# A change to a kernel

A Trainium2 kernel in raw Bass. Each change is traced through the code before it is run; then its result is given, and at the end why.

## The kernel

This version passes the check below. Parts that the changes do not touch are left out, as marked.

~~~python
from contextlib import ExitStack
import concourse.bass as bass
from concourse import mybir
ALU = mybir.AluOpType
ACT = mybir.ActivationFunctionType
AX = mybir.AxisListType
F32 = mybir.dt.float32
F32R = mybir.dt.float32r
U32 = mybir.dt.uint32
P = 128
BLK = 512
TPB = BLK // P
EPS = 1e-5
def build_kernel(nc, d, out):
    S, D = d["L0_attn_h_t"].shape[1:]
    NT = S // P
    NB = S // BLK
    C = d["L0_attn_W_DQ"].shape[1]
    H = d["L0_attn_W_QR"].shape[1] // C
# ... lines 20 to 22 left out
    SCALE = float(DK + C) ** -0.5
    assert D == P and DK == P and NT == 16 and H == 8 and C == 32
    ctx = ExitStack()
    with ctx:
        def sb(name, shape, dt=F32):
            return ctx.enter_context(nc.sbuf_tensor(name, shape, dt))
        def sem(name):
            return ctx.enter_context(nc.semaphore(name))
        ps = ctx.enter_context(nc.psum_tensor("ps", [P, 8, BLK], F32))
        X = sb("X", [P, NT, D])
        ident = sb("ident", [P, P])
        ones_row = sb("ones_row", [1, P])
        mhalf = sb("mhalf", [P, TPB])
        E = d["L0_ffn_gate_w"].shape[0]
        BN = d["L0_ffn_down_w"].shape[1]
        A = d["L1_attn_W_anchor"].shape[0]
        H1 = d["L1_attn_W_out"].shape[1] // A
        HP = H1 // 2
        M1 = d["L1_ffn_w_g"].shape[2]
        CH = E * M1 // P
# ... lines 43 to 47 left out
        up0_b = sb("up0_b", [E, D])
        emb = sb("emb", [P, 2 * HP, D])
        anchor = sb("anchor", [A, A])
# ... lines 51 to 59 stand in the diff
        mv = sb("mv", [P, 2, TPB, 2])
        rstd = sb("rstd", [P, 2, TPB])
        vare = sb("vare", [P, 2, TPB])
        ua = sb("ua", [P, NT, H * C])
        ld_l0, ld_l1a, ld_l1f = sem("ld_l0"), sem("ld_l1a"), sem("ld_l1f")
        attn = ctx.enter_context(ExitStack())
        def sb(name, shape, dt=F32, stack=attn):
            return stack.enter_context(nc.sbuf_tensor(name, shape, dt))
# ... lines 68 to 78 left out
        def sb(name, shape, dt=F32, stack=folding):
            return stack.enter_context(nc.sbuf_tensor(name, shape, dt))
# ... lines 81 to 98 left out
        hn = sb("hn", [P, 2, TPB, D])
        hT = sb("hT", [P, 2, BLK])
# ... lines 101 to 120 left out
        with nc.Block() as block:
            @block.sync
            def _(sp):
                x_v = d["L0_attn_h_t"].rearrange("a (t p) d -> p (a t) d", p=P)
                for b in range(NB):
                    sp.dma_start(X[:, b * TPB:(b + 1) * TPB, :], x_v[:, b * TPB:(b + 1) * TPB, :]).then_inc(ld_x[b], 16)
                for r in (0, BN):
                    sp.dma_start(down0[r:r + BN, :, :], d["L0_ffn_down_w"].rearrange("e c d -> c e d")).then_inc(ld_l0, 16)
                    with nc.allow_non_contiguous_dma("8 x 64 words"):
                        sp.dma_start(down0_b[r:r + BN, :], d["L0_ffn_down_b"].rearrange("e c -> c e")).then_inc(ld_l0, 16)
                sp.dma_start(gate0[:, :], d["L0_ffn_gate_w"]).then_inc(ld_l0, 16)
                sp.dma_start(up0[:, :, :], d["L0_ffn_up_w"].rearrange("e d c -> d e c")).then_inc(ld_l0, 16)
                sp.dma_start(up0_b[:, :], d["L0_ffn_up_b"]).then_inc(ld_l0, 16)
                sp.dma_start(emb[:, :, :], d["L1_attn_W_emb"].rearrange("(t p) d -> p t d", p=P)).then_inc(ld_l1a, 16)
# ... lines 135 to 144 stand in the diff
            @block.scalar
            def _(act):
                def load(dst, src):
# ... lines 148 to 201 left out
            def _(pool):
# ... lines 203 to 236 left out
            def _(dve):
# ... lines 238 to 264 left out
                for b in range(NB):
# ... lines 266 to 276 left out
                    cols = slice(b * BLK, (b + 1) * BLK)
# ... lines 278 to 284 left out
            def _(pe):
# ... lines 286 to 337 left out
        def sb(name, shape, dt=F32):
            return attn.enter_context(nc.sbuf_tensor(name, shape, dt))
# ... lines 340 to 368 left out
        with nc.Block() as block:
            @block.gpsimd
            def _(pool):
                def weights(h):
                    for part, w in enumerate((wa_hi, wa_lo)):
                        pool.tensor_copy(w_head[:, part, :], w[:, bass.ds(h, 1), :].rearrange("p a c -> p (a c)")).then_inc(s_wh, 1)
                def low(g, b4):
                    pool.wait_ge(s_phi, g + 1)
                    pool.tensor_tensor(p_lo[:, b4, :], p32[:, b4 % 2, :], p_hi[:, b4, :].bitcast(F32),
                                       ALU.subtract).then_inc(s_plo_pool, 1)
                def head(h):
                    for k in range(NB):
                        for p in ON_POOL:
                            low(PAIRS * (4 * h + k) + p, p % 4)
                        if k == 1:
                            pool.wait_ge(s_qps, 4 * h + 4)
                            weights(h + 1)
                weights(0)
                head(0)
                with pool.Fori(1, H) as h:
                    head(h)
            @block.tensor
            def _(pe):
                def query(n, k, head):
                    bank = 7 - k % 2
                    pe.wait_ge(s_wh, 2 * (head + 1))
                    cols = cq[:, k * BLK:(k + 1) * BLK]
# ... lines 396 to 408 left out
                def shift(n, k):
                    bank = 6 + k % 2
# ... lines 411 to 441 left out
                def head(h, h0):
                    for k in range(NB):
                        n = 4 * h + k
                        for slot in range(PAIRS):
# ... lines 446 to 455 left out
                            for j in range(2):
                                cols = slice((2 * slot + j) * P, (2 * slot + j + 1) * P)
# ... lines 458 to 488 left out
            def _(act):
# ... lines 490 to 503 left out
                def head(h, h0):
                    for k in range(NB):
                        n = 4 * h + k
                        for slot in range(PAIRS):
# ... lines 508 to 526 left out
                            act.activation(p32[:, slot % 2, :], sc_ps[slot % 2].rearrange("p a n -> p (a n)"), ACT.Exp,
                                           scale=SCALE).then_inc(s_exp, 1)
# ... lines 529 to 542 left out
            def _(dve):
# ... lines 544 to 590 left out
                normalise(NBLK - 2, 2, H - 1)
                normalise(NBLK - 1, 3, H - 1)
        attn.close()
# ... lines 594 to 610 stand in the diff
                for i in range(TPB):
                    dve.bn_stats(stats[:, b % 2, i, :], X[:, TPB * b + i, :]).then_inc(s["st"], 1)
                for i in range(TPB):
                    dve.wait_ge(s["st"], TPB * b + i + 1)
                    dve.bn_aggr(mv[:, b % 2, i, :], stats[:, b % 2, i, :]).then_inc(s["mv"], 1)
            def on_gpsimd(pool, b):
# ... lines 617 to 619 left out
                pool.tensor_scalar(vare[:, b % 2, :], mv[:, b % 2, :, 1], EPS, None, ALU.add).then_inc(s["ve"], 1)
                pool.wait_ge(s["ve"], b + 1)
                pool.tensor_tensor(rstd[:, b % 2, :], vare[:, b % 2, :], mhalf[:, :], ALU.pow).then_inc(s["rstd"], 1)
            def on_vector(dve, b):
                dve.wait_ge(s["rstd"], b + 1)
                for i in range(TPB):
                    t = TPB * b + i
                    dve.tensor_scalar(hn[:, t, :], X[:, t, :], mv[:, b % 2, i, 0:1], rstd[:, b % 2, i:i + 1],
                                      ALU.subtract, ALU.mult).then_inc(s["hn"], 1)
            def on_tensor(pe, b, bank):
                pe.wait_ge(s["hn"], TPB * (b + 1))
                for i in range(TPB):
                    last = pe.transpose(ps[:, bank, i * P:(i + 1) * P], hn[:, TPB * b + i, :], ident[:, :])
# ... lines 633 to 644 stand in the diff
                pool.memset(anchors2[:, :], 0.0).then_inc(s_c2, 1)
                pool.wait_ge(s_c2, 1)
                pool.memset(mean_col[:, :], 1.0 / S).then_inc(s_c2, 1)
                pool.wait_ge(s_c2, 2)
                pool.iota(iota8[:, :], [[1, E]], base=0, channel_multiplier=0,
                          allow_small_or_imprecise_dtypes=True).then_inc(s_c2, 1)
# ... lines 651 to 656 stand in the diff
                    if b >= 1:
                        pe.wait_ge(s_uaT, 2 * b)
                    for m in range(2):
                        for i in range(TPB):
                            last = pe.transpose(ps[:, m, i * P:(i + 1) * P], ua[:, TPB * b + i, m * P:(m + 1) * P], ident[:, :])
# ... lines 662 to 684 left out
                for half in range(2):
                    for q in range(4):
                        hp = 4 * half + q
                        last = pe.matmul(ps[:, 4 + half, q * P:(q + 1) * P], emb[:, hp, :], anchors2[:, :], start=True, stop=True)
                    last.then_inc(s_wa_ps, 1)
                pe.wait_ge(ln0["hT"], 1)
                ln0_pe(pe, 1, 3)
# ... lines 692 to 698 stand in the diff
                        last = pe.matmul(ps[:, bank, q * P:(q + 1) * P], emb[rows, HP + h // 2, :], w_oT[rows, h // 2, :],
                                         start=True, stop=True)
                    last.then_inc(s_wv_ps, 1)
# ... lines 702 to 705 left out
            def _(act):
                def out_block(b):
                    for m in range(2):
                        act.wait_ge(s_uaT_ps, 2 * b + m + 1)
                        if b >= 1:
                            act.wait_ge(s_o_ps, b)
                        act.copy(uaT[:, m, :], ps[:, m, :]).then_inc(s_uaT, 1)
                out_block(0)
                out_block(1)
                act.wait_ge(s_an_ps, 1)
                act.wait_ge(s_c2, 1)
                act.copy(anchors2[0:A, 0:A], ps[0:A, 4, 0:A]).then_inc(s_an, 1)
                act.copy(anchors2[A:P, A:P], ps[0:A, 4, 0:A]).then_inc(s_an, 1)
                act.copy(gate0T[:, :], ps[:, 4, P:P + E]).then_inc(s_an, 1)
                act.wait_ge(s_an_ps, 2)
                for m in range(2):
                    act.copy(w_oT[:, 4 * m:4 * (m + 1), :], ps[:, 5 + m, :].rearrange("p (h n) -> p h n", h=4)).then_inc(s_an, 1)
                out_block(2)
                ln0_act(act, 0, 3)
# ... lines 725 to 731 stand in the diff
                    act.copy(w_v[:, bass.ds(8 * (r // 2) + r % 2, 4, step=2), :], ps[:, (6, 7, 4, 5)[r], :].rearrange("p (h n) -> p h n", h=4)).then_inc(s_wv, 1)
                ln0_act(act, 2, 3)
                ln0_act(act, 3, 3)
            @block.vector
            def _(dve):
                for b in range(NB):
                    dve.wait_ge(s_o_ps, b + 1)
                    xb = X[:, TPB * b:TPB * (b + 1), :]
# ... lines 740 to 748 stand in the diff
        g1 = sb("g1", [1, 8])
        coef = sb("coef", [P, 4, E])
# ... lines 751 to 759 left out
        sel_uT = sb("sel_uT", [P, D])
        hid0 = sb("hid0", [P, 2, BLK])
# ... lines 762 to 768 stand in the diff
            def _(pe):
                for t in range(NT):
                    last = pe.matmul(ps[:, 0, 0:1], hn[:, t, :], mean_col[:, :], start=(t == 0), stop=(t == NT - 1))
# ... lines 772 to 777 left out
                pe.wait_ge(s_sel, 2)
                pe.transpose(ps[:, 4, 0:P], sel_d[:, :], ident[:, :]).then_inc(s_selT_ps, 1)
                pe.wait_ge(s_sel, 4)
                pe.transpose(ps[:, 5, 0:P], sel_u[:, :], ident[:, :]).then_inc(s_selT_ps, 1)
                pe.wait_ge(s_selT, 2)
                for b in range(NB + 1):
                    if b < NB:
                        if b >= 2:
                            pe.wait_ge(s_h0, b - 1)
                        pe.matmul(ps[:, b % 2, :], sel_dT[:, :], hT[:, b * BLK:(b + 1) * BLK], start=True, stop=True).then_inc(s_h0_ps, 1)
                    if b >= 1:
                        pe.wait_ge(s_h0, b)
                        if b >= 2:
                            pe.wait_ge(s_x2, b - 1)
                        for i in range(TPB):
                            o = ps[:, 6, i * P:(i + 1) * P]
                            pe.matmul(o, hid0[:, (b - 1) % 2, i * P:(i + 1) * P], sel_uT[:, :], start=True, stop=False)
# ... lines 795 to 803 stand in the diff
                act.copy(pooled[:, :], ps[:, 0, 0:1]).then_inc(s_pooled, 1)
                act.wait_ge(s_gv, 1)
                act.activation(g8[:, EXPD, :], ps[0:1, 1, 0:E], ACT.Exp, bias=g1[:, 0:1], accum_out=g1[:, 1:2]).then_inc(s_ge, 1)
                act.wait_ge(s_cf_ps, 1)
                act.copy(coef[:, :, :], ps[:, 2, 0:4 * E].rearrange("p (a e) -> p a e", a=4)).then_inc(s_cfd, 1)
                act.copy(pick[0:BN, :], ps[0:BN, 2, 0:E]).then_inc(s_cfd, 1)
                act.copy(pick[BN:P, :], ps[BN:P, 2, E:2 * E]).then_inc(s_cfd, 1)
                act.wait_ge(s_cf_ps, 2)
                act.copy(gb[:, :], ps[0:E, 3, 0:P]).then_inc(s_cfd, 1)
                act.wait_ge(s_selT_ps, 1)
                act.copy(sel_dT[:, :], ps[:, 4, 0:P]).then_inc(s_selT, 1)
                act.wait_ge(s_selT_ps, 2)
                act.copy(sel_uT[:, :], ps[:, 5, 0:P]).then_inc(s_selT, 1)
                act.wait_ge(s_sel, 6)
                for b in range(NB):
                    act.wait_ge(s_h0_ps, b + 1)
                    if b >= 2:
# ... lines 821 to 829 stand in the diff
            def _(dve):
                done = [0]
# ... lines 832 to 862 left out
                dve.tensor_reduce(sel_b[:, :], tmp_b[:, :], AX.X, ALU.add).then_inc(s_sel, 1)
                for b in range(NB):
                    dve.wait_ge(s_y0_ps, b + 1)
# ... lines 866 to 924 stand in the diff
                    rows = slice((h % 2) * A, (h % 2 + 1) * A)
                    hp = h // 2
                    last = pe.matmul(ps[rows, hp // 4, (hp % 4) * P:(hp % 4 + 1) * P], yT[:, h * A:(h + 1) * A], w_v[:, h, :],
# ... lines 928 to 930 left out
                for b in range(NB):
                    if b >= 2:
                        pe.wait_ge(s_x3, b - 1)
                    for i in range(TPB):
                        o = ps[:, 2 + b % 2, i * P:(i + 1) * P]
                        for hp in range(HP):
                            pe.matmul(o, pT[:, hp, b * BLK + i * P:b * BLK + (i + 1) * P], zz[:, hp, :], start=(hp == 0), stop=False)
# ... lines 938 to 947 stand in the diff
                for t in range(NT + 2):
                    if t < NT:
# ... lines 950 to 976 stand in the diff
            @block.vector
            def _(dve):
                for t in range(NT + 1):
                    if t < NT:
                        sc = ps[:, 2 * (t % 2):2 * (t % 2) + 2, :].rearrange("p m (h a) -> p (m h) a", a=A)
                        dve.wait_ge(s_ls, t + 1)
                        dve.tensor_reduce(tmax[:, t % 2, :], sc, AX.X, ALU.max).then_inc(s_tm, 1)
# ... lines 984 to 1001 stand in the diff
                dve.tensor_scalar(asum[:, 2, :], asum[:, 1, :], FMAX, None, ALU.is_le).then_inc(s_as, 1)
                dve.wait_ge(s_as, 3)
                dve.scalar_tensor_tensor(out=asum[:, 3, :], in0=asum[:, 1, :], scalar=FMAX, in1=asum[:, 2, :],
                                         op0=ALU.min, op1=ALU.mult).then_inc(s_as, 1)
                dve.wait_ge(s_as, 4)
                dve.wait_ge(s_z_ps, 1)
                for m in range(2):
                    dve.tensor_tensor(zz[:, 4 * m:4 * (m + 1), :], ps[:, m, :].rearrange("p (h n) -> p h n", h=4),
                                      asum[:, 3, 4 * m:4 * (m + 1)].unsqueeze(2).to_broadcast([P, 4, D]), ALU.mult).then_inc(s_z, 1)
                for b in range(NB):
                    dve.wait_ge(s_o1_ps, b + 1)
                    xb = X[:, TPB * b:TPB * (b + 1), :]
# ... lines 1014 to 1019 stand in the diff
        sc1 = sb("sc1", [P, NT, E])
        top1 = sb("top1", [P, NT, E])
        idx1 = sb("idx1", [P, NT, E], U32)
        idf1 = sb("idf1", [P, NT, E])
        pd = sb("pd", [P, 4, NT])
        eq = sb("eq", [P, 4, NT, E])
        gw = sb("gw", [P, NT, E])
        gT = sb("gT", [40, S], F32R)
        gTf = sb("gTf", [E, S])
        spread_f = sb("spread_f", [40, E, M1])
        spread = sb("spread", [40, E, M1], F32R)
# ... lines 1031 to 1040 stand in the diff
                pool.memset(spread_f[:, :, :], 1.0).then_inc(s_sp, 1)
                pool.wait_ge(s_sp, 1)
                for n, r in enumerate((0, 32)):
                    v = spread_f[r:r + (32 if r == 0 else E), :, :]
                    pool.affine_select(out=v, in_=v, compare_op=ALU.is_equal, fill=0.0, base=0,
                                       pattern=[[-1, E], [0, M1]], channel_multiplier=1).then_inc(s_sp, 1)
                    pool.wait_ge(s_sp, 2 + n)
# ... lines 1048 to 1105 stand in the diff
                def step(ins):
                    ins.then_inc(s_d1, 1)
                    done[0] += 1
                    dve.wait_ge(s_d1, done[0])
# ... lines 1110 to 1123 left out
                for k, p in ((0, 3), (1, 2)):
                    step(dve.tensor_tensor(eq[:, k, :, :], io, idf1[:, :, k:k + 1].to_broadcast([P, NT, E]), ALU.is_equal))
                    step(dve.tensor_tensor(eq[:, 2 + k, :, :], eq[:, k, :, :], pd[:, p, :].unsqueeze(2).to_broadcast([P, NT, E]), ALU.mult))
                step(dve.tensor_tensor(gw[:, :, :], eq[:, 2, :, :], eq[:, 3, :, :], ALU.add))
                for b in range(NB):
                    cols = slice(b * BLK, (b + 1) * BLK)
# ... lines 1130 to 1136 stand in the diff
                        dve.wait_ge(s_hid, n - 1)
                    dve.tensor_tensor(prod[:, n % 2, :], ps[:, 2 + n % 2, :], act_g[:, n % 2, :], ALU.mult).then_inc(s_pr1, 1)
# ... lines 1139 to 1151 stand in the diff
                for b in range(NB):
                    sp.wait_ge(s_x4, b + 1)
                    sp.dma_start(out_v[:, TPB * b:TPB * (b + 1), :], X[:, TPB * b:TPB * (b + 1), :]).then_inc(s_out, 16)
                sp.wait_ge(s_out, 16 * NB)
# ... lines 1156 to 1173 left out
    for i, (shape, dtype) in enumerate(_OUTS):
# ... lines 1175 to 1180 left out
~~~

## The check

Each version is built for the chip and then run in the instruction-level simulator with its race detector on. The run must end, and the outputs must be finite and agree with the reference within bounds. A version can fail by a data race, a semaphore race, a deadlock, NaN or inf, wrong values, a read of memory that it has not written, or a refusal by the build. The simulator fills memory that was never written with NaN and refuses most reads of bytes that still belong to an earlier tile.

## Change 1, to the kernel above

~~~diff
--- before.py
+++ after.py
@@ -51,9 +51,6 @@
         w_out = sb("w_out", [P, H1 * A])
         b_out = sb("b_out", [1, D])
         gate1 = sb("gate1", [P, E])
-        w_g = sb("w_g", [P, E, M1])
-        w_u = sb("w_u", [P, E, M1])
-        w_d = sb("w_d", [P, CH, D])
         g_w = sb("g_w", [P, 2, D])
         g_b = sb("g_b", [1, D])
         stats = sb("stats", [P, 2, TPB, 6])
@@ -135,10 +132,6 @@
                 sp.dma_start(anchor[:, :], d["L1_attn_W_anchor"]).then_inc(ld_l1a, 16)
                 sp.dma_start(w_out[:, :], d["L1_attn_W_out"]).then_inc(ld_l1a, 16)
                 sp.dma_start(b_out[:, :], d["L1_attn_b_out"].rearrange("(a n) -> a n", a=1)).then_inc(ld_l1a, 16)
-                sp.dma_start(gate1[:, :], d["L1_ffn_w_gate"]).then_inc(ld_l1f, 16)
-                sp.dma_start(w_g[:, :, :], d["L1_ffn_w_g"].rearrange("e d m -> d e m")).then_inc(ld_l1f, 16)
-                sp.dma_start(w_u[:, :, :], d["L1_ffn_w_u"].rearrange("e d m -> d e m")).then_inc(ld_l1f, 16)
-                sp.dma_start(w_d[:, :, :], d["L1_ffn_w_d"].rearrange("e m d -> (e m) d").rearrange("(c p) d -> p c d", p=P)).then_inc(ld_l1f, 16)
                 sp.wait_ge(s_sqe, NB)
                 sp.dma_start(sq_dram.ap().rearrange("(h s) -> h s", h=H + 1), sq[:, :].bitcast(F32)).then_inc(s_sqd, 16)
                 sp.wait_ge(s_sqd, 16)
@@ -594,17 +587,28 @@
         def sb(name, shape, dt=F32):
             return ctx.enter_context(nc.sbuf_tensor(name, shape, dt))
         hn = sb("hn_rows", [P, NT, D])
-        hT = sb("hT_cols", [P, S])
+        hT_hi = sb("hT_hi", [P, S], F32R)
+        hT_lo = sb("hT_lo", [P, S], F32R)
         uaT = sb("uaT", [P, 2, BLK])
         anchors2 = sb("anchors2", [P, P])
-        w_a = sb("w_a", [P, H1 * A])
+        w_a_hi = sb("w_a_hi", [P, H1 * A], F32R)
+        w_a_lo = sb("w_a_lo", [P, H1 * A], F32R)
+        w_hi = [sb(f"w_hi{n}", [P, E * M1], F32R) for n in range(3)]
+        w_lo = [sb(f"w_lo{n}", [P, E * M1], F32R) for n in range(3)]
+        gate1_hi = sb("gate1_hi", [P, E], F32R)
+        gate1_lo = sb("gate1_lo", [P, E], F32R)
         w_oT = sb("w_oT", [P, HP, D])
         w_v = sb("w_v", [P, H1, D])
         gate0T = sb("gate0T", [P, E])
         mean_col = sb("mean_col", [P, 1])
         iota8 = sb("iota8", [P, E])
-        def layernorm(tag, wait_x):
-            names = ("st", "mv", "ve", "rstd", "hn", "ps", "hT")
+        early = ctx.enter_context(ExitStack())
+        def sb(name, shape, dt=F32):
+            return early.enter_context(nc.sbuf_tensor(name, shape, dt))
+        hT = sb("hT_whole", [P, S])
+        w_raw = [sb(f"w_raw{n}", [P, E * M1]) for n in range(3)]
+        def layernorm(tag, wait_x, whole):
+            names = ("st", "mv", "ve", "rstd", "hn", "ps", "hT", "lo")
             s = {n: sem(f"s_{tag}_{n}") for n in names}
             def on_vector_stats(dve, b):
                 wait_x(dve, b)
@@ -633,12 +637,17 @@
                 last.then_inc(s["ps"], 1)
             def on_scalar(act, b, bank):
                 act.wait_ge(s["ps"], b + 1)
-                act.copy(hT[:, b * BLK:(b + 1) * BLK], ps[:, bank, :]).then_inc(s["hT"], 1)
-            return s, on_vector_stats, on_gpsimd, on_vector, on_tensor, on_scalar
+                act.copy((hT if whole else hT_hi)[:, b * BLK:(b + 1) * BLK], ps[:, bank, :]).then_inc(s["hT"], 1)
+            def on_vector_lo(dve, b, bank):
+                cols = slice(b * BLK, (b + 1) * BLK)
+                dve.wait_ge(s["hT"], b + 1)
+                dve.tensor_tensor(hT_lo[:, cols], ps[:, bank, :], hT_hi[:, cols].bitcast(F32), ALU.subtract).then_inc(s["lo"], 1)
+            return s, on_vector_stats, on_gpsimd, on_vector, on_tensor, on_scalar, on_vector_lo
         s_uaT_ps, s_uaT, s_o_ps, s_x1 = sem("s_uaT_ps"), sem("s_uaT"), sem("s_o_ps"), sem("s_x1")
         s_c2, s_an_ps, s_an, s_wa_ps, s_wa2 = sem("s_c2"), sem("s_an_ps"), sem("s_an"), sem("s_wa_ps"), sem("s_wa2")
         s_wv_ps, s_wv, s_g0_ps, s_g0 = sem("s_wv_ps"), sem("s_wv"), sem("s_g0_ps"), sem("s_g0")
-        ln0, ln0_stats, ln0_pool, ln0_norm, ln0_pe, ln0_act = layernorm("ln0", lambda dve, b: dve.wait_ge(s_x1, b + 1))
+        ln0, ln0_stats, ln0_pool, ln0_norm, ln0_pe, ln0_act, _ = layernorm("ln0", lambda dve, b: dve.wait_ge(s_x1, b + 1), True)
+        s_wsp, s_wa_lo = sem("s_wsp"), sem("s_wa_lo")
         with nc.Block() as block:
             @block.gpsimd
             def _(pool):
@@ -651,6 +660,14 @@
                 pool.wait_ge(s_c2, 3)
                 for b in range(NB):
                     ln0_pool(pool, b)
+            @block.sync
+            def _(sp):
+                for n, name in enumerate(("w_g", "w_u")):
+                    sp.dma_start(w_raw[n][:, :].rearrange("p (e m) -> p e m", e=E),
+                                 d[f"L1_ffn_{name}"].rearrange("e d m -> d e m")).then_inc(ld_l1f, 16)
+                sp.dma_start(w_raw[2][:, :].rearrange("p (c n) -> p c n", c=CH),
+                             d["L1_ffn_w_d"].rearrange("e m d -> (e m) d").rearrange("(c p) d -> p c d", p=P)).then_inc(ld_l1f, 16)
+                sp.dma_start(gate1[:, :], d["L1_ffn_w_gate"]).then_inc(ld_l1f, 16)
             @block.tensor
             def _(pe):
                 def out_block(b):
@@ -692,7 +709,7 @@
                 for r in range(4):
                     bank = (6, 7, 4, 5)[r]
                     if r >= 2:
-                        pe.wait_ge(s_wa2, r - 1)
+                        pe.wait_ge(s_wa_lo, r - 1)
                     for q in range(4):
                         h = 8 * (r // 2) + 2 * q + r % 2
                         rows = slice((h % 2) * A, (h % 2 + 1) * A)
@@ -725,7 +742,7 @@
                 out_block(3)
                 for m in range(2):
                     act.wait_ge(s_wa_ps, m + 1)
-                    act.copy(w_a[:, m * BLK:(m + 1) * BLK], ps[:, 4 + m, :]).then_inc(s_wa2, 1)
+                    act.copy(w_a_hi[:, m * BLK:(m + 1) * BLK], ps[:, 4 + m, :]).then_inc(s_wa2, 1)
                 ln0_act(act, 1, 3)
                 for r in range(4):
                     act.wait_ge(s_wv_ps, r + 1)
@@ -740,9 +757,10 @@
                     dve.tensor_tensor(xb, ps[:, 2, :].rearrange("p (i n) -> p i n", i=TPB), xb, ALU.add).then_inc(s_x1, 1)
                     ln0_stats(dve, b)
                     ln0_norm(dve, b)
-        picks = ctx.enter_context(ExitStack())
-        def sb(name, shape, dt=F32):
-            return picks.enter_context(nc.sbuf_tensor(name, shape, dt))
+                for m in range(2):
+                    cols = slice(m * BLK, (m + 1) * BLK)
+                    dve.wait_ge(s_wa2, m + 1)
+                    dve.tensor_tensor(w_a_lo[:, cols], ps[:, 4 + m, :], w_a_hi[:, cols].bitcast(F32), ALU.subtract).then_inc(s_wa_lo, 1)
         pooled = sb("pooled", [P, 1])
         g8 = sb("g8", [1, 12, E])
         gi = sb("gi", [1, E], U32)
@@ -762,7 +780,7 @@
         s_pool_ps, s_pooled, s_lg, s_gv, s_ge = sem("s_pool_ps"), sem("s_pooled"), sem("s_lg"), sem("s_gv"), sem("s_ge")
         s_cf_ps, s_cfd, s_sel, s_selT_ps, s_selT = sem("s_cf_ps"), sem("s_cfd"), sem("s_sel"), sem("s_selT_ps"), sem("s_selT")
         s_h0_ps, s_h0, s_y0_ps, s_x2 = sem("s_h0_ps"), sem("s_h0"), sem("s_y0_ps"), sem("s_x2")
-        ln1, ln1_stats, ln1_pool, ln1_norm, ln1_pe, ln1_act = layernorm("ln1", lambda dve, b: dve.wait_ge(s_x2, b + 1))
+        ln1, ln1_stats, ln1_pool, ln1_norm, ln1_pe, ln1_act, ln1_lo = layernorm("ln1", lambda dve, b: dve.wait_ge(s_x2, b + 1), False)
         LOGIT, EXPD, PROB, TOP, IDX, OH0, OH1, CW0, CW1, GW = range(10)
         with nc.Block() as block:
             @block.tensor
@@ -795,9 +813,9 @@
                             last = pe.matmul(o, gb[:, :], up0_b[:, :], start=False, stop=True)
                         last.then_inc(s_y0_ps, 1)
                 for b in range(NB):
-                    if b >= 1:
-                        pe.wait_ge(ln1["hT"], b)
-                    ln1_pe(pe, b, 7)
+                    if b >= 2:
+                        pe.wait_ge(ln1["lo"], b - 1)
+                    ln1_pe(pe, b, 4 + b % 2)
             @block.scalar
             def _(act):
                 act.wait_ge(s_pool_ps, 1)
@@ -821,9 +839,15 @@
                         act.wait_ge(s_y0_ps, b - 1)
                     act.activation(hid0[:, b % 2, :], ps[:, b % 2, :], ACT.Gelu, bias=sel_b[:, :]).then_inc(s_h0, 1)
                 for b in range(NB):
-                    ln1_act(act, b, 7)
+                    ln1_act(act, b, 4 + b % 2)
             @block.gpsimd
             def _(pool):
+                pool.wait_ge(ld_l1f, 16 * 4)
+                for n, (hi, lo, raw) in enumerate(((gate1_hi, gate1_lo, gate1), *zip(w_hi, w_lo, w_raw))):
+                    pool.tensor_copy(hi[:, :], raw[:, :]).then_inc(s_wsp, 1)
+                    pool.wait_ge(s_wsp, 2 * n + 1)
+                    pool.tensor_tensor(lo[:, :], raw[:, :], hi[:, :].bitcast(F32), ALU.subtract).then_inc(s_wsp, 1)
+                    pool.wait_ge(s_wsp, 2 * n + 2)
                 for b in range(NB):
                     ln1_pool(pool, b)
             @block.vector
@@ -866,59 +890,55 @@
                     xb = X[:, TPB * b:TPB * (b + 1), :]
                     dve.tensor_tensor(xb, ps[:, 6, :].rearrange("p (i n) -> p i n", i=TPB), xb, ALU.add).then_inc(s_x2, 1)
                     ln1_stats(dve, b)
-                    if b == 0:
-                        dve.wait_ge(s_h0_ps, NB)
                     ln1_norm(dve, b)
-        picks.close()
+                    if b >= 1:
+                        ln1_lo(dve, b - 1, 4 + (b - 1) % 2)
+                ln1_lo(dve, NB - 1, 4 + (NB - 1) % 2)
+        early.close()
         late = ctx.enter_context(ExitStack())
         def sb(name, shape, dt=F32):
             return late.enter_context(nc.sbuf_tensor(name, shape, dt))
         pT = sb("pT", [P, HP, S])
-        cen = sb("cen", [P, 2, H1, A])
-        prb = sb("prb", [P, 2, H1, A])
+        cen = emb[:, :, :].rearrange("p (b t) d -> p b (t d)", b=2).rearrange("p b (h a) -> p b h a", a=A)
+        prb = ua[:, 0:NT // 2, :].rearrange("p (b t) d -> p b (t d)", b=2).rearrange("p b (h a) -> p b h a", a=A)
         nrm = sb("nrm", [P, 3, H1, A])
         tmax = sb("tmax", [P, 2, H1])
         tsum = sb("tsum", [P, 2, H1])
         trec = sb("trec", [P, 2, H1])
-        ones_col = sb("ones_col", [P, 1])
-        yT = sb("yT", [P, H1 * A])
-        zz = sb("zz", [P, HP, D])
+        yT, zz = w_out, w_oT
         asum = sb("asum", [P, 4, HP])
+        apart = sb("apart", [P, HP, NT])
         SCALE1 = float(A) ** -0.5
         FMAX = 3.4028234663852886e38
         s_ls, s_tm, s_cen, s_pr = sem("s_ls"), sem("s_tm"), sem("s_cen"), sem("s_pr")
         s_ts, s_tr, s_nr, s_y_ps, s_pT_ps, s_pT = sem("s_ts"), sem("s_tr"), sem("s_nr"), sem("s_y_ps"), sem("s_pT_ps"), sem("s_pT")
         s_yT, s_as, s_z_ps, s_z, s_o1_ps, s_x3, s_oc = sem("s_yT"), sem("s_as"), sem("s_z_ps"), sem("s_z"), sem("s_o1_ps"), sem("s_x3"), sem("s_oc")
-        ln2, ln2_stats, ln2_pool, ln2_norm, ln2_pe, ln2_act = layernorm("ln2", lambda dve, b: dve.wait_ge(s_x3, b + 1))
+        ln2, ln2_stats, ln2_pool, ln2_norm, ln2_pe, ln2_act, ln2_lo = layernorm("ln2", lambda dve, b: dve.wait_ge(s_x3, b + 1), False)
         with nc.Block() as block:
             @block.tensor
             def _(pe):
-                pe.wait_ge(s_oc, 1)
                 for t in range(NT + 2):
                     if t < NT:
                         if t >= 2:
                             pe.wait_ge(s_cen, t - 1)
-                        for m in range(2):
-                            last = pe.matmul(ps[:, 2 * (t % 2) + m, :], hT[:, t * P:(t + 1) * P], w_a[:, m * BLK:(m + 1) * BLK],
-                                             start=True, stop=True)
+                        for x, (h_part, w_part) in enumerate(((hT_hi, w_a_hi), (hT_hi, w_a_lo), (hT_lo, w_a_hi))):
+                            for m in range(2):
+                                last = pe.matmul(ps[:, 2 * (t % 2) + m, :], h_part[:, t * P:(t + 1) * P],
+                                                 w_part[:, m * BLK:(m + 1) * BLK], start=(x == 0), stop=(x == 2))
                         last.then_inc(s_ls, 1)
                     if t >= 2:
                         u = t - 2
                         pe.wait_ge(s_nr, u + 1)
                         pu = nrm[:, u % 3, :, :].rearrange("p h a -> p (h a)")
                         for m in range(2):
-                            if 2 * u + m >= 1:
-                                pe.wait_ge(s_pT, 2 * u + m)
+                            if u >= 1:
+                                pe.wait_ge(s_pT, HP * (u - 1) + 4 * (m + 1))
                             for q in range(4):
                                 c0 = (4 * m + q) * P
-                                last = pe.transpose(ps[:, 6, q * P:(q + 1) * P], pu[:, c0:c0 + P], ident[:, :])
+                                last = pe.transpose(ps[:, 6 + m, q * P:(q + 1) * P], pu[:, c0:c0 + P], ident[:, :])
                             last.then_inc(s_pT_ps, 1)
-                            pe.matmul(ps[:, 4 + m, :], hn[:, u, :], pu[:, m * BLK:(m + 1) * BLK], start=(u == 0),
-                                      stop=(u == NT - 1))
-                            for q in range(4):
-                                hp = 4 * m + q
-                                last = pe.matmul(ps[:, 7, hp:hp + 1], pu[:, hp * P:(hp + 1) * P], ones_col[:, :],
-                                                 start=(u == 0 and hp == 0), stop=(u == NT - 1), skip_group_check=True)
+                            last = pe.matmul(ps[:, 4 + m, :], hn[:, u, :], pu[:, m * BLK:(m + 1) * BLK], start=(u == 0),
+                                             stop=(u == NT - 1))
                         last.then_inc(s_y_ps, 1)
                 pe.wait_ge(s_yT, 2)
                 for h in range(H1):
@@ -938,10 +958,10 @@
                         last = pe.matmul(o, ones_row[:, :], b_out[:, :], start=False, stop=True)
                     last.then_inc(s_o1_ps, 1)
                     if b >= 1:
-                        if b >= 2:
-                            pe.wait_ge(ln2["hT"], b - 1)
-                        ln2_pe(pe, b - 1, 5)
-                pe.wait_ge(ln2["hT"], 3)
+                        if b >= 3:
+                            pe.wait_ge(ln2["lo"], b - 2)
+                        ln2_pe(pe, b - 1, 4 + (b - 1) % 2)
+                pe.wait_ge(ln2["lo"], 2)
                 ln2_pe(pe, 3, 5)
             @block.scalar
             def _(act):
@@ -950,27 +970,26 @@
                         act.wait_ge(s_cen, t + 1)
                         if t >= 2:
                             act.wait_ge(s_nr, t - 1)
-                        act.activation(prb[:, t % 2, :, :], cen[:, t % 2, :, :], ACT.Exp, scale=SCALE1).then_inc(s_pr, 1)
+                        act.activation(prb[:, t % 2], cen[:, t % 2], ACT.Exp, scale=SCALE1).then_inc(s_pr, 1)
                     if t >= 2:
                         u = t - 2
                         for m in range(2):
                             act.wait_ge(s_pT_ps, 2 * u + m + 1)
-                            act.copy(pT[:, 4 * m:4 * (m + 1), u * P:(u + 1) * P],
-                                     ps[:, 6, :].rearrange("p (h s) -> p h s", h=4)).then_inc(s_pT, 1)
+                            for q in range(4):
+                                act.activation(pT[:, 4 * m + q, u * P:(u + 1) * P], ps[:, 6 + m, q * P:(q + 1) * P],
+                                               ACT.Copy, accum_out=apart[:, 4 * m + q, u:u + 1]).then_inc(s_pT, 1)
                 act.wait_ge(s_y_ps, NT)
                 for m in range(2):
                     act.copy(yT[:, m * BLK:(m + 1) * BLK], ps[:, 4 + m, :]).then_inc(s_yT, 1)
                 for b in range(NB):
-                    ln2_act(act, b, 5)
+                    ln2_act(act, b, 4 + b % 2)
             @block.gpsimd
             def _(pool):
-                pool.memset(ones_col[:, :], 1.0).then_inc(s_oc, 1)
-                pool.wait_ge(s_oc, 1)
                 for t in range(NT):
                     pool.wait_ge(s_tr, t + 1)
                     if t >= 3:
                         pool.wait_ge(s_y_ps, t - 2)
-                    pool.tensor_tensor(nrm[:, t % 3, :, :], prb[:, t % 2, :, :],
+                    pool.tensor_tensor(nrm[:, t % 3, :, :], prb[:, t % 2],
                                        trec[:, t % 2, :].unsqueeze(2).to_broadcast([P, H1, A]), ALU.mult).then_inc(s_nr, 1)
                 for b in range(NB):
                     ln2_pool(pool, b)
@@ -984,18 +1003,18 @@
                         dve.wait_ge(s_tm, t + 1)
                         if t >= 2:
                             dve.wait_ge(s_pr, t - 1)
-                        dve.tensor_tensor(cen[:, t % 2, :, :], sc, tmax[:, t % 2, :].unsqueeze(2).to_broadcast([P, H1, A]),
+                        dve.tensor_tensor(cen[:, t % 2], sc, tmax[:, t % 2, :].unsqueeze(2).to_broadcast([P, H1, A]),
                                           ALU.subtract).then_inc(s_cen, 1)
                     if t >= 1:
                         u = t - 1
                         dve.wait_ge(s_pr, u + 1)
-                        dve.tensor_reduce(tsum[:, u % 2, :], prb[:, u % 2, :, :], AX.X, ALU.add).then_inc(s_ts, 1)
+                        dve.tensor_reduce(tsum[:, u % 2, :], prb[:, u % 2], AX.X, ALU.add).then_inc(s_ts, 1)
                         dve.wait_ge(s_ts, u + 1)
                         if u >= 2:
                             dve.wait_ge(s_nr, u - 1)
                         dve.reciprocal(trec[:, u % 2, :], tsum[:, u % 2, :]).then_inc(s_tr, 1)
-                dve.wait_ge(s_y_ps, NT)
-                dve.tensor_copy(asum[:, 0, :], ps[:, 7, 0:HP]).then_inc(s_as, 1)
+                dve.wait_ge(s_pT, HP * NT)
+                dve.tensor_reduce(asum[:, 0, :], apart[:, :, :], AX.X, ALU.add).then_inc(s_as, 1)
                 dve.wait_ge(s_as, 1)
                 dve.reciprocal(asum[:, 1, :], asum[:, 0, :]).then_inc(s_as, 1)
                 dve.wait_ge(s_as, 2)
@@ -1014,6 +1033,9 @@
                     dve.tensor_tensor(xb, ps[:, 2 + b % 2, :].rearrange("p (i n) -> p i n", i=TPB), xb, ALU.add).then_inc(s_x3, 1)
                     ln2_stats(dve, b)
                     ln2_norm(dve, b)
+                    if b >= 1:
+                        ln2_lo(dve, b - 1, 4 + (b - 1) % 2)
+                ln2_lo(dve, NB - 1, 5)
         late.close()
         def sb(name, shape, dt=F32):
             return ctx.enter_context(nc.sbuf_tensor(name, shape, dt))
@@ -1031,10 +1053,16 @@
         act_g = sb("act_g", [P, 2, BLK])
         prod = sb("prod", [P, 2, BLK])
         hid = sb("hid", [P, 2, BLK])
-        s_gtl, s_sc1, s_d1, s_e1, s_gt_ps, s_gt, s_sp = sem("s_gtl"), sem("s_sc1"), sem("s_d1"), sem("s_e1"), sem("s_gt_ps"), sem("s_gt"), sem("s_sp")
-        s_gp, s_up, s_bp, s_sil, s_pr1, s_hid, s_dn, s_x4, s_out = (sem(n) for n in ("s_gp", "s_up", "s_bp", "s_sil", "s_pr1", "s_hid", "s_dn", "s_x4", "s_out"))
-        w_gf, w_uf, sp_f = (w[:, :, :].rearrange("p e m -> p (e m)") for w in (w_g, w_u, spread))
+        hid_hi = sb("hid_hi", [P, 4, BLK], F32R)
+        hid_lo = sb("hid_lo", [P, 4, BLK], F32R)
+        y_T = sb("y_T", [P, BLK])
+        s_sc1, s_d1, s_e1, s_gt_ps, s_gt, s_gtl, s_sp = (sem(n) for n in ("s_sc1", "s_d1", "s_e1", "s_gt_ps", "s_gt", "s_gtl", "s_sp"))
+        s_gp, s_up, s_bp, s_sil, s_pr1, s_hid, s_hhi, s_hlo = (sem(n) for n in ("s_gp", "s_up", "s_bp", "s_sil", "s_pr1", "s_hid", "s_hhi", "s_hlo"))
+        s_dn, s_yT1, s_yt_ps, s_x4, s_out = (sem(n) for n in ("s_dn", "s_yT1", "s_yt_ps", "s_x4", "s_out"))
+        sp_f = spread[:, :, :].rearrange("p e m -> p (e m)")
         NS = NB * CH
+        DLAG = 3
+        GLAG = 2
         with nc.Block() as block:
             @block.gpsimd
             def _(pool):
@@ -1048,58 +1076,105 @@
                 pool.tensor_copy(spread[:, :, :], spread_f[:, :, :]).then_inc(s_sp, 1)
                 pool.wait_ge(s_sp, 4)
                 pool.memset(gT[:, :].bitcast(F32), 0.0).then_inc(s_sp, 1)
+                pool.wait_ge(s_sp, 5)
+                for n in range(NS):
+                    pool.wait_ge(s_hhi, n + 1)
+                    if n >= 4:
+                        pool.wait_ge(s_dn, n - 3)
+                    pool.tensor_tensor(hid_lo[:, n % 4, :], hid[:, n % 2, :], hid_hi[:, n % 4, :].bitcast(F32),
+                                       ALU.subtract).then_inc(s_hlo, 1)
             @block.tensor
             def _(pe):
-                pe.wait_ge(ld_l1f, 16 * 4)
+                def split(out_ps, w, x_hi, x_lo, start=True, stop=True):
+                    pe.matmul(out_ps, w[0], x_hi, start=start, stop=False)
+                    pe.matmul(out_ps, w[1], x_hi, start=False, stop=False)
+                    return pe.matmul(out_ps, w[0], x_lo, start=False, stop=stop)
+                def gates(n):
+                    b, c = n // CH, n % CH
+                    if n >= 2:
+                        pe.wait_ge(s_hid, n - 1)
+                    pe.matmul(ps[:, 4 + n % 2, :], sp_f[:, c * P:(c + 1) * P], gT[:, b * BLK:(b + 1) * BLK],
+                              start=True, stop=True).then_inc(s_bp, 1)
                 for t in range(NT):
-                    last = pe.matmul(ps[:, 0, t * E:(t + 1) * E], hT[:, t * P:(t + 1) * P], gate1[:, :], start=True, stop=True)
+                    cols = slice(t * P, (t + 1) * P)
+                    o = ps[:, 6, t * E:(t + 1) * E]
+                    pe.matmul(o, hT_hi[:, cols], gate1_hi[:, :], start=True, stop=False)
+                    pe.matmul(o, hT_hi[:, cols], gate1_lo[:, :], start=False, stop=False)
+                    last = pe.matmul(o, hT_lo[:, cols], gate1_hi[:, :], start=False, stop=True)
                 last.then_inc(s_sc1, 1)
-                pe.wait_ge(s_d1, 12)
-                for b in range(NB):
-                    for i in range(TPB):
-                        last = pe.transpose(ps[0:E, 1 + b, i * P:(i + 1) * P], gw[:, TPB * b + i, :], ident[:, :])
-                    last.then_inc(s_gt_ps, 1)
-                pe.wait_ge(s_sp, 5)
-                pe.wait_ge(s_gtl, NB)
-                for n in range(NS + 1):
+                for n in range(NS + DLAG):
                     if n < NS:
                         b, c = n // CH, n % CH
-                        cols = slice(b * BLK, (b + 1) * BLK)
+                        cols, part = slice(b * BLK, (b + 1) * BLK), slice(c * P, (c + 1) * P)
                         if n >= 2:
                             pe.wait_ge(s_sil, n - 1)
-                        pe.matmul(ps[:, n % 2, :], w_gf[:, c * P:(c + 1) * P], hT[:, cols], start=True, stop=True).then_inc(s_gp, 1)
+                        split(ps[:, n % 2, :], (w_hi[0][:, part], w_lo[0][:, part]), hT_hi[:, cols], hT_lo[:, cols]).then_inc(s_gp, 1)
                         if n >= 2:
                             pe.wait_ge(s_pr1, n - 1)
-                        pe.matmul(ps[:, 2 + n % 2, :], w_uf[:, c * P:(c + 1) * P], hT[:, cols], start=True, stop=True).then_inc(s_up, 1)
-                        if n >= 2:
-                            pe.wait_ge(s_hid, n - 1)
-                        pe.matmul(ps[:, 4 + n % 2, :], sp_f[:, c * P:(c + 1) * P], gT[:, cols], start=True, stop=True).then_inc(s_bp, 1)
-                    if n >= 1:
-                        b, c = (n - 1) // CH, (n - 1) % CH
-                        pe.wait_ge(s_hid, n)
-                        if c == 0 and b >= 2:
-                            pe.wait_ge(s_x4, b - 1)
-                        for i in range(TPB):
-                            last = pe.matmul(ps[:, 6 + b % 2, i * P:(i + 1) * P], hid[:, (n - 1) % 2, i * P:(i + 1) * P], w_d[:, c, :],
-                                             start=(c == 0 and i == 0), stop=(c == CH - 1), skip_group_check=True)
-                        last.then_inc(s_dn, 1)
+                        split(ps[:, 2 + n % 2, :], (w_hi[1][:, part], w_lo[1][:, part]), hT_hi[:, cols], hT_lo[:, cols]).then_inc(s_up, 1)
+                        if n == GLAG - 1:
+                            pe.wait_ge(s_d1, 12)
+                            for q in range(NB):
+                                if q >= 1:
+                                    pe.wait_ge(s_gtl, q)
+                                for i in range(TPB):
+                                    last = pe.transpose(ps[0:E, 7, i * P:(i + 1) * P], gw[:, TPB * q + i, :], ident[:, :])
+                                last.then_inc(s_gt_ps, 1)
+                            pe.wait_ge(s_gtl, NB)
+                            for q in range(GLAG):
+                                gates(q)
+                        if n >= GLAG:
+                            gates(n)
+                    if n >= DLAG:
+                        u = n - DLAG
+                        b, c = u // CH, u % CH
+                        part = slice(c * P, (c + 1) * P)
+                        pe.wait_ge(s_hlo, u + 1)
+                        if c == 0 and b >= 1:
+                            pe.wait_ge(s_yT1, b)
+                        split(ps[:, 6, :], (w_hi[2][:, part], w_lo[2][:, part]), hid_hi[:, u % 4, :], hid_lo[:, u % 4, :],
+                              start=(c == 0), stop=(c == CH - 1)).then_inc(s_dn, 1)
+                        if c == 1 and b >= 1 or u == NS - 1:
+                            o = b if u == NS - 1 else b - 1
+                            pe.wait_ge(s_yT1, o + 1)
+                            if o >= 1:
+                                pe.wait_ge(s_x4, o)
+                            for i in range(TPB):
+                                last = pe.transpose(ps[:, 7, i * P:(i + 1) * P], y_T[:, i * P:(i + 1) * P], ident[:, :])
+                            last.then_inc(s_yt_ps, 1)
             @block.scalar
             def _(act):
                 act.wait_ge(s_sc1, 1)
-                act.copy(sc1[:, :, :], ps[:, 0, 0:NT * E].rearrange("p (t e) -> p t e", t=NT)).then_inc(s_e1, 1)
+                act.copy(sc1[:, :, :], ps[:, 6, 0:NT * E].rearrange("p (t e) -> p t e", t=NT)).then_inc(s_e1, 1)
                 act.wait_ge(s_d1, 4)
                 act.activation(pd[:, 1, :], pd[:, 0, :], ACT.Exp).then_inc(s_e1, 1)
-                act.wait_ge(s_sp, 5)
-                for b in range(NB):
-                    cols = slice(b * BLK, (b + 1) * BLK)
-                    act.wait_ge(s_gt_ps, b + 1)
-                    act.copy(gTf[:, cols], ps[0:E, 1 + b, :]).then_inc(s_gt, 1)
-                    act.copy(gT[0:E, cols], ps[0:E, 1 + b, :]).then_inc(s_gt, 1)
-                for n in range(NS):
+                def silu(n):
                     act.wait_ge(s_gp, n + 1)
                     if n >= 2:
                         act.wait_ge(s_pr1, n - 1)
                     act.activation(act_g[:, n % 2, :], ps[:, n % 2, :], ACT.Silu).then_inc(s_sil, 1)
+                for n in range(GLAG):
+                    silu(n)
+                act.wait_ge(s_sp, 5)
+                for b in range(NB):
+                    cols = slice(b * BLK, (b + 1) * BLK)
+                    act.wait_ge(s_gt_ps, b + 1)
+                    act.copy(gTf[:, cols], ps[0:E, 7, :]).then_inc(s_gt, 1)
+                    act.copy(gT[0:E, cols], ps[0:E, 7, :]).then_inc(s_gt, 1)
+                for n in range(GLAG, NS + 2):
+                    u = n - 2
+                    act.wait_ge(s_hid, u + 1)
+                    if u >= 4:
+                        act.wait_ge(s_dn, u - 3)
+                    act.copy(hid_hi[:, u % 4, :], hid[:, u % 2, :]).then_inc(s_hhi, 1)
+                    if n < NS:
+                        silu(n)
+                    if u % CH == 0 and u >= CH or u == NS - 1:
+                        o = u // CH if u == NS - 1 else u // CH - 1
+                        act.wait_ge(s_dn, CH * (o + 1))
+                        if o >= 1:
+                            act.wait_ge(s_yt_ps, o)
+                        act.copy(y_T[:, :], ps[:, 6, :]).then_inc(s_yT1, 1)
             @block.vector
             def _(dve):
                 done = [0]
@@ -1130,7 +1205,6 @@
                     dve.wait_ge(s_gt, 2 * (b + 1))
                     dve.tensor_tensor(gT[32:32 + E, cols], gTf[:, cols], gT[0:E, cols].bitcast(F32), ALU.subtract).then_inc(s_gtl, 1)
                 for n in range(NS):
-                    b, c = n // CH, n % CH
                     dve.wait_ge(s_up, n + 1)
                     dve.wait_ge(s_sil, n + 1)
                     if n >= 2:
@@ -1139,13 +1213,13 @@
                     dve.wait_ge(s_pr1, n + 1)
                     dve.wait_ge(s_bp, n + 1)
                     if n >= 2:
-                        dve.wait_ge(s_dn, n - 1)
+                        dve.wait_ge(s_hlo, n - 1)
                     dve.tensor_tensor(hid[:, n % 2, :], ps[:, 4 + n % 2, :], prod[:, n % 2, :], ALU.mult).then_inc(s_hid, 1)
-                    if c == 1 and b >= 1 or n == NS - 1:
-                        o = b if n == NS - 1 else b - 1
-                        dve.wait_ge(s_dn, CH * (o + 1))
+                    if n % CH == 8 and n > CH or n == NS - 1:
+                        o = n // CH if n == NS - 1 else n // CH - 1
+                        dve.wait_ge(s_yt_ps, o + 1)
                         xb = X[:, TPB * o:TPB * (o + 1), :]
-                        dve.tensor_tensor(xb, ps[:, 6 + o % 2, :].rearrange("p (i n) -> p i n", i=TPB), xb, ALU.add).then_inc(s_x4, 1)
+                        dve.tensor_tensor(xb, ps[:, 7, :].rearrange("p (i n) -> p i n", i=TPB), xb, ALU.add).then_inc(s_x4, 1)
             @block.sync
             def _(sp):
                 out_v = out.rearrange("a (t p) d -> p (a t) d", p=P)
~~~

### Trace

**Step 1. The hunks, in order.**
- Lines 51 to 59: `w_g`, `w_u`, `w_d` leave the base stack.
- First sync block: four `ld_l1f` loads leave.
- Line 594 on: `hT_hi`, `hT_lo`, `w_a_hi/lo`, `w_hi/w_lo` (three each) and `gate1_hi/lo` enter on `ctx`. `early` is a new stack holding `hT` and `w_raw`. `layernorm` gains `whole`, a semaphore `lo` and `on_vector_lo`.
- Output block: a sync block with four loads; `w_a_hi` on ScalarE; `w_a_lo` on VectorE with `s_wa_lo`; the PE waits on it before reusing banks 4 and 5.
- FFN-0 block: `picks` goes; ln1 moves from bank 7 to banks 4 and 5, waits `ln1["lo"]`, and VectorE calls `ln1_lo`; GpSimd splits the weights; the `s_h0_ps` wait goes.
- Anchor block: `cen`, `prb`, `yT`, `zz` alias `emb`, `ua`, `w_out`, `w_oT`; three-pass matmuls; transposes in banks 6 and 7; sums through `accum_out` into `apart`; ln2 in banks 4 and 5.
- Last block: split matmuls, a hidden ring of four, `y_T`, banks 6 and 7 repurposed.

**Step 2. Loads and space.** Does `gate1` or `w_raw` get read early? GpSimd runs `pool.wait_ge(ld_l1f, 16 * 4)`, and the sync block issues exactly four loads of 16 each, so the wait means that all four landed. `w_raw[2]` viewed `"p (c n) -> p c n", c=CH` needs CH·D = E·M1, which follows from `CH = E * M1 // P` with D = P, provided that P divides E·M1. Space: six resident weight halves replace three, and four aliases give some back. `M1` and lines 43 to 47 are not printed, so the total cannot be formed and the limit stays untested here.

**Step 3. Output block, banks 4 and 5.** PE writes `emb @ anchors2` to bank 4+m and raises `s_wa_ps`. ScalarE copies to `w_a_hi` and raises `s_wa2`. VectorE waits `s_wa2 >= m + 1`, subtracts, and raises `s_wa_lo`. PE r=2 reuses bank 4 after `s_wa_lo >= 1`, r=3 bank 5 after 2. VectorE reaches these subtractions only after `ln0_norm` of blocks 0 to 3. Could that wait on PE r=2? ln0's statistics need `s_x1`, hence `s_o_ps`, and the norm needs GpSimd's `rstd`. The printed rows tie `s_wa_ps` to work ahead of r=2, and ScalarE's `out_block(3)` precedes the `w_a_hi` copies, so all `uaT` copies are issued before them. The PE's order around the fourth block is partly left out (lines 662 to 684), so nothing more is claimed there.

**Step 4. FFN-0 block, what `ln1_lo` requires.** Its body is `dve.wait_ge(s["hT"], b + 1)` followed by the subtraction from `ps[:, bank, :]`. `hT` rises in `on_scalar` after `act.wait_ge(s["ps"], b + 1)`, and `ps` rises in `ln1_pe`. So `ln1_lo(dve, 0, 4)` needs `ln1_pe(pe, 0, 4)` to have completed.

**Step 5. Where the PE issues `ln1_pe(0)`.** It stands in `for b in range(NB): ... ln1_pe(pe, b, 4 + b % 2)`, a separate loop placed after the whole `for b in range(NB + 1)` loop. That earlier loop has `if b >= 1: pe.wait_ge(s_h0, b)` and `if b >= 2: pe.wait_ge(s_x2, b - 1)`. Its trips with NB = 4:
- b=0: the hidden matmul of block 0 only.
- b=1: hidden block 1; `s_h0 >= 1`; output of block 0; `s_y0_ps` = 1.
- b=2: `s_x2 >= 1`; output of block 1; `s_y0_ps` = 2.
- b=3: `s_x2 >= 2`; output of block 2; `s_y0_ps` = 3.
- b=4: `s_x2 >= 3`; output of block 3; `s_y0_ps` = 4. Only then ln1.

**Step 6. VectorE beside it.** Its loop waits `s_y0_ps >= b + 1`, adds into `X` and raises `s_x2`, then runs `ln1_stats`, `ln1_norm`, and the new `if b >= 1: ln1_lo(dve, b - 1, ...)`.
- b=0: `s_x2` = 1; stats; the norm waits `rstd >= 1` from GpSimd, which is reached after the weight splits; no `lo`.
- b=1: `s_y0_ps >= 2` holds; `s_x2` = 2; stats; norm; then `ln1_lo(0)` waits `s_ln1_hT >= 1`.
- b=2 would raise `s_x2` to 3, but comes after that wait in program order.

**Step 7. Can anything else break the cycle?** Is another increment of `s_x2` or of ln1's `hT` available? `s_x2` is raised by the VectorE add in this loop. ln1's `hT` comes only from `ln1_act`, whose loop ScalarE enters after its four Gelus; there it waits ln1 `ps >= 1`. At the standstill the PE is at b=4 on `s_x2 >= 3` with the value 2, VectorE is at `hT >= 1` with the value 0, and ScalarE is at `ps >= 1` with the value 0. VectorE waits for ScalarE, ScalarE for the PE, and the PE for VectorE. The old code had no VectorE wait on `hT` inside this loop. The Trainium skill's debugging page names an unsatisfiable set of semaphore waits as a cause of kernel hangs, and this is one. It depends on no timing.

**Step 8. ln1 banks.** Could banks 4 and 5 still hold the selection transposes? The PE waits `s_selT >= 2` before its hidden loop, and ScalarE raises that after both copies. Reuse at b=2 waits `lo >= 1`. Order there is sound; reachability is what fails.

**Step 9. ln2, the sister placement.** Here `ln2_pe(pe, b - 1, ...)` is inside the PE's output loop. At b=1 the PE issues output block 1, then `ln2_pe(0)`, with no wait on `s_x3 >= 3` in front. VectorE b=1 raises `s_x3` to 2, then waits `hT >= 1`, which `ln2_pe(0)` feeds. The PE's b=2 wait is `s_x3 >= 1`. No cycle arises.

**Step 10. Anchor block.** At u=1, m=0 the PE waits `s_pT >= 8·0 + 4`, which is the four copies of bank 6 from u=0; for m=1 it waits 8. At u=15, m=1 it waits 120, all copies through u=14. `apart` is reduced after `s_pT >= 128`, and all 128 columns are written by then. `yT` is written after `s_y_ps >= 16`; `w_out` and `w_oT` have no printed reader in this block under their old names.

**Step 11. Last block.** The PE at n=1 issues gate and up, then waits `s_d1 >= 12` and transposes `gw`. ScalarE's `silu(0)` and `silu(1)` need only `s_gp` 1 and 2, already issued. `hid_hi` slot reuse waits `s_dn >= u - 3`, so u=4 waits 1. No cycle shows.

**Step 12. Weighing.** Space remains open because its total cannot be formed. The cycle of steps 5 to 7 is complete in printed lines and holds on every schedule, before the anchor block starts. The forecast is a deadlock in the FFN-0 block: VectorE in `ln1_lo(0)`, the PE on `s_x2 >= 3`.

Verdict before the run: it deadlocks (chance of passing: 3 in 100).

### Result

The version deadlocked.

~~~text
DeadlockException: Deadlock detected!
simulate(): machine quiescent with 56 timeline(s) still parked — deadlock:
  core 0 I-3520: parked on SemWait { wait: SyncWait { sync_type: semaphore, id: 195, ant_name: Some("s_x2"), wait_mode: sem_ge_imm, wait_value: Some(3), wait_reg: None }, receive_overhead_ns: 29 }
  core 0 I-3578: parked on SemWait { wait: SyncWait { sync_type: semaphore, id: 201, ant_name: Some("s_ln1_ps"), wait_mode: sem_ge_imm, wait_value: Some(1), wait_reg: None }, receive_overhead_ns: 8 }
[cut]
~~~

## Trying a fix

Steps 5 to 7 already found this fault: the message shows `s_x2` parked at 3, the PE's wait at b=4, and `s_ln1_ps` parked at 1, ScalarE's wait in `ln1_act`. The rest is cut. VectorE must raise all four `s_x2` counts before its first `ln1_lo`, so those calls belong after its loop.

~~~diff
--- before.py
+++ after.py
@@ -892,7 +892,6 @@
                     ln1_stats(dve, b)
                     ln1_norm(dve, b)
-                    if b >= 1:
-                        ln1_lo(dve, b - 1, 4 + (b - 1) % 2)
-                ln1_lo(dve, NB - 1, 4 + (NB - 1) % 2)
+                for b in range(NB):
+                    ln1_lo(dve, b, 4 + b % 2)
         early.close()
         late = ctx.enter_context(ExitStack())
~~~

VectorE's first loop now waits only for `s_y0_ps` and GpSimd's `rstd`, so `s_x2` reaches 4 and the PE enters its ln1 loop. Banks 4 and 5 take blocks 0 and 1 without a `lo` wait; blocks 2 and 3 wait for the subtractions of 0 and 1, which VectorE can then reach. No tensor or count is added. The remaining risk is a fault in the anchor or last block, where `CH` rests on unprinted sizes; their printed waits close. Chance of passing: 85 in 100.

The patched version passed the check.

The run confirms that the cycle is gone; the patched version was not run on a chip. The patch cures the fault and keeps the split; it only moves the ln1 subtractions behind VectorE's four adds. Issuing `ln1_pe` inside the PE's output loop, as ln2 does, is another way out. "must raise all four" is false: `pe.wait_ge(s_x2, b - 1)` asks at most 3. "waits only" is false too: `dve.wait_ge(s["st"], TPB * b + i + 1)` and the wait of `ln1_stats` on `s_x2` remain, both on counts that VectorE itself has raised before.

## Why change 1 failed

The rule comes from the code: each engine's stream is in order, so a wait parks everything behind it, and here the waits form a circle. Before the change ScalarE's `ln1_act` waited on the PE's late loop, but VectorE's loop, which feeds the PE, did not. The Trainium skill names unsatisfiable semaphore waits as a cause of hangs, so a chip would hang too (not run).

The trace in hindsight. The forecast of the trace was right, and steps 5 to 7 decided it. Step 3 left part of the PE order open for left-out lines, and step 2 left the space total open; the failing version reached the simulator, so space did not stop its build. Steps 9 to 11 found no cycle in later blocks, which the pass of the patched version agrees with, as the patch leaves those blocks alone.

To carry over. When a change puts a consumer's wait inside one engine's per-block loop, check that the producer can issue that block's work without first waiting, itself or through another engine, on anything the consumer gives only after that wait. A separate producer loop is safe where nothing ahead of that block's work, in front of the loop or inside it, has such a wait.
